# Rotary causal attention with a relu-squared feed-forward before and after it

A Trainium2 kernel in raw Bass, and a series of changes to it. Each change is traced through the code, then its result is given.

`ffn_phase` runs twice over eight 512-token chunks, and `attention_phase` between them runs eight head groups of four query chunks, each chunk over its 128-key blocks. In attention the tensor engine's `find` fills the halves of `m_ps`; the vector engine reduces them to row maxima, negates them in three bf16 parts, and the turned parts are loaded as extra rows of `qT`, so that `scores` are already shifted. The scalar engine exponentiates `s_ps` into `probs`, gpsimd zeroes the masked diagonal, `products` accumulates in `o_ps`, and the sums are turned through `t_ps` and normalised. The search for maxima runs ahead of the scores in numbered slots, 40 per head group, some of them inside the preceding group. Within a phase, order between engines is kept by semaphore counts, and a few semaphores start with free credits such as `FREE_P`, `FREE_S` and `FREE_M`.

## The inputs

The reference program's inputs, by name, type and shape:

~~~text
L0_attn_x: float32 [2, 2048, 256]
L0_attn_Wq: float32 [256, 256]
L0_attn_Wk: float32 [256, 256]
L0_attn_Wv: float32 [256, 256]
L0_attn_bv: float32 [256]
L0_attn_Wo: float32 [256, 256]
L0_attn_bo: float32 [256]
L0_ffn_W_fc: float32 [1024, 256]
L0_ffn_W_proj: float32 [256, 1024]
~~~

## The kernel

This version passes the check below. Parts that the changes do not touch are left out, as marked.

~~~python
import concourse.bass as bass
from concourse import mybir
from contextlib import ExitStack
F32 = mybir.dt.float32
F32R = mybir.dt.float32r
BF16 = mybir.dt.bfloat16
ALU = mybir.AluOpType
ACT = mybir.ActivationFunctionType
AX = mybir.AxisListType
P = 128
E = 256
EC = E // P
F = 1024
FC = F // P
B = 2
S = 2048
TOK = B * S
CH = 512
T = CH // P
NC = TOK // CH
H = 16
D = 16
G = 4
NG = H // G
EPS = 1e-5
BETA = 0.9
THRESHOLD = 1.0
STEPS = 5
HB = 3
LAG = 2
QS, KS = (0, 0, 1, 1, 0, 2), (0, 1, 0, 1, 2, 0)
NT = len(QS)
KR = NT * D
KC = KR + 3
NEG = -3.0e38
def ffn_phase(nc, first, src, dst, w, io):
    tag = "a" if first else "c"
    with ExitStack() as ctx:
        def sb(name, shape, dt=F32):
            return ctx.enter_context(nc.sbuf_tensor(f"{name}_{tag}", shape, dt))
        def pb(name, shape, dt=F32):
            return ctx.enter_context(nc.psum_tensor(f"{name}_{tag}", shape, dt))
        def sem(name):
            return ctx.enter_context(nc.semaphore(f"{name}_{tag}"))
        PN = 3 * E if first else E
# ... lines 46 to 96 left out
        CONSTS = 16 * (4 if first else 2)
        SP = 3 * (STEPS - 1) + 1
        def rows(ap, c):
            return ap[bass.ds(c * CH, CH), :].rearrange("(t p) e -> p t e", p=P)
        def pipeline(eng, body):
            lo, hi, end = (3, NC - 1, NC + 2) if first else (2, NC - 1, NC + 1)
            def at(it, n):
                body(it, n + 1 < NC, n < NC, 1 <= n <= NC, first and n >= 2)
# ... lines 105 to 112 left out
        def _(sp):
            sp.dma_start(ident[:, :], w["ident"]).then_inc(s["const_in"], 16)
            sp.dma_start(bias[:, :], w["bv" if first else "bo"].partition_broadcast(P)).then_inc(s["const_in"], 16)
            if first:
                for tab, name in ((cosb, "cos"), (sinb, "sin")):
# ... lines 118 to 126 left out
            def body(it, pre, ffn, post, tail):
                if pre:
                    if first:
                        sp.wait_ge(s["pre_norm"], it + 1)
                    else:
                        sp.wait_ge(s["xb_done"], it + 1)
                        sp.wait_ge(s["a_T"], it + 1)
                        sp.dma_start(ain[:, :, :], rows(io["attn"], it + 1)).then_inc(s["a_in"], 16)
                    sp.dma_start(xin[:, :, :], rows(src, it + 1)).then_inc(s["x_in"], 16)
                if post:
                    m = it - 1
                    sp.wait_ge(s["sum_done"], m + 1)
                    sp.dma_start(rows(dst, m), xsum[:, :, :]).then_inc(s["sum_out"], 16)
                if first and ffn:
                    sp.dma_start(xres[:, :, :], rows(src, it)).then_inc(s["res_in"], 16)
                if tail:
                    j = it - 2
                    sp.wait_ge(s["fill_evac"], 6 * j + 6)
                    for a in range(3):
                        sp.dma_start(io["qkT"][a].rearrange("(k p) n -> p k n", p=P)[:, :, bass.ds(j * CH, CH)],
                                     qkT[:, a, :, :]).then_inc(s["qkT_out"], 16)
                if first and post:
                    sp.wait_ge(s["v_evac"], it)
                    sp.dma_start(rows(io["v"], it - 1), v[:, :, :]).then_inc(s["v_out"], 16)
# ... lines 151 to 157 left out
            def std(which, c, l):
                act.wait_ge(s[which + "_var"], c + 1)
                act.activation(l[:, 1, :], l[:, 0, :], ACT.Sqrt).then_inc(s[which + "_std"], 1)
            def high(which, c, hi):
                act.wait_ge(s[which + "_T"], c + 1)
                act.activation(hi[:, :, :], tps[:, :, :], ACT.Copy).then_inc(s[which + "_hi"], 1)
# ... lines 164 to 169 left out
            def body(it, pre, ffn, post, tail):
                j = it - 2
                for f in range(FC):
                    if ffn:
                        n = it * FC + f
                        act.wait_ge(s["up_done"], n + 1)
                        if f >= 2 or post:
                            act.wait_ge(s["sq_done"], n - 1)
                        act.activation(relu[:, f % 2, :], ups[:, f % 2, :], ACT.Relu).then_inc(s["relu_done"], 1)
                        act.wait_ge(s["relu_done"], n + 1)
                        if f >= HB or post:
                            act.wait_ge(s["down_done"], n - HB + 1)
                        act.activation(h_hi[:, f % HB, :], relu[:, f % 2, :], ACT.Square).then_inc(s["hi_done"], 1)
                    if first and post and f == 3:
                        std("mid", it - 1, mln)
                    if first and pre and f == 4:
                        std("pre", it + 1, ln)
                    if tail and f == 4:
                        act.wait_ge(s["rope_done"], 2 * T * (j + 1))
                        act.wait_ge(s["fill_done"], 6 * j)
                        act.activation(parts[:, 0, :, :], rq[:, :, :], ACT.Copy).then_inc(s["p0_done"], 1)
                    if tail and f == 5:
                        act.wait_ge(s["rest_done"], j + 1)
                        act.activation(parts[:, 1, :, :], rest[:, :, :], ACT.Copy).then_inc(s["p1_done"], 1)
                    if first and post and f == 6:
                        act.wait_ge(s["qk_done"], T * (it - 1))
                        high("mid", it - 1, mT_hi)
                    if not first and pre and f == 3:
                        act.wait_ge(s["o_done"], it + 1)
                        act.wait_ge(s["a_T"], it + 2)
                        act.activation(mT_hi[:, :, :], tps[:, :, :], ACT.Copy).then_inc(s["a_hi"], 1)
                    if not first and pre and f == 6:
                        std("pre", it + 1, ln)
                if pre:
                    act.wait_ge(s["up_done"], FC * it + FC)
                    high("pre", it + 1, xT_hi)
                if tail:
                    parts_evac(j, 0)
                if ffn:
                    act.wait_ge(s["down_done"], FC * it + FC)
                    act.wait_ge(s["spike"], SP * it)
                    act.activation(y[:, :, :], yps[:, :, :], ACT.Copy).then_inc(s["y_evac"], 1)
                if tail:
                    for k in range(1, 6):
                        parts_evac(j, k)
                if first and post:
                    for t in range(T):
                        act.wait_ge(s["qk_done"], T * (it - 1) + t + 1)
                        if t == 0:
                            act.wait_ge(s["rope_done"], 2 * T * (it - 1))
                        act.activation(qk[:, t, :], gps[:, t % 2, :], ACT.Copy).then_inc(s["qk_evac"], 1)
# ... lines 221 to 232 left out
        def _(dve):
# ... lines 234 to 303 left out
            def body(it, pre, ffn, post, tail):
                j = it - 2
                for f in range(FC):
                    if ffn:
                        n = it * FC + f
                        dve.wait_ge(s["sq_done"], n + 1)
                        dve.wait_ge(s["hi_done"], n + 1)
                        if f >= HB or post:
                            dve.wait_ge(s["down_done"], n - HB + 1)
                        dve.tensor_tensor(h_lo[:, f % HB, :], hsq[:, f % 2, :], h_hi[:, f % HB, :].bitcast(F32),
                                          ALU.subtract).then_inc(s["lo_done"], 1)
                    if first:
                        if post and f == 2:
                            sum_(it - 1)
                            dve.wait_ge(s["sum_done"], it)
                            norm_stats("mid", it - 1, xsum, mstats, mmv, mln)
                        if post and f == 3:
                            norm("mid", it - 1, xsum, xm, mmv, mln)
                        if pre and f == 4:
                            dve.wait_ge(s["x_in"], 16 * (it + 2))
                            norm_stats("pre", it + 1, xin, stats, mv, ln)
                        if pre and f == 5:
                            norm("pre", it + 1, xin, xn, mv, ln)
                        if tail and f == 4:
                            dve.wait_ge(s["p0_done"], j + 1)
                            dve.tensor_tensor(rest[:, :, :], rq[:, :, :], parts[:, 0, :, :], ALU.subtract)\
                               .then_inc(s["rest_done"], 1)
                        if tail and f == 5:
                            dve.wait_ge(s["p1_done"], j + 1)
                            dve.tensor_tensor(parts[:, 2, :, :], rest[:, :, :], parts[:, 1, :, :], ALU.subtract)\
                               .then_inc(s["p2_done"], 1)
                        if post and f == 6:
                            low("mid", it - 1, mT_hi, mT_lo)
                    else:
                        if post and f < 5:
                            spikes(it - 1, 3 * f, min(3 * f + 3, SP))
                        if pre and f == 3:
                            low("a", it + 1, mT_hi, mT_lo)
                        if pre and f == 5:
                            attn_sum(it + 1)
                            norm_stats("pre", it + 1, x2, stats, mv, ln)
                        if pre and f == 6:
                            norm("pre", it + 1, x2, xn, mv, ln)
                        if post and f == 7:
                            sum_(it - 1)
                if pre:
                    low("pre", it + 1, xT_hi, xT_lo)
                if first and ffn:
                    spikes(it, 0, SP)
                if first and post:
                    dve.wait_ge(s["v_done"], it)
                    dve.wait_ge(s["v_out"], 16 * (it - 1))
                    dve.tensor_tensor(v[:, :, :], tps[:, :, :].rearrange("p c (t e) -> p (c t) e", e=E),
                                      bias[:, :].unsqueeze(1).broadcast_to([P, T, E]), ALU.add)\
                       .then_inc(s["v_evac"], 1)
            for i, (st, hi, lo) in enumerate(split):
                dve.wait_ge(s["w_hi"], i + 1)
                dve.tensor_tensor(lo, st, hi.bitcast(F32), ALU.subtract).then_inc(s["w_lo"], 1)
            if first:
                dve.wait_ge(s["x_in"], 16)
                norm_stats("pre", 0, xin, stats, mv, ln)
                norm("pre", 0, xin, xn, mv, ln)
            else:
                low("a", 0, mT_hi, mT_lo)
                attn_sum(0)
# ... lines 369 to 373 left out
        def _(pool):
            def rope(j, t):
# ... lines 376 to 378 left out
                def table(tab):
                    return tab[:, bass.ds(T * j + t, 1), :, :].rearrange("p o k i -> p (o k) i").unsqueeze(2)\
                        .broadcast_to([P, 2, H, D // 2])
                for n, (half, tab) in enumerate(((0, cosb), (1, sinb), (0, sinb), (1, cosb))):
                    pool.tensor_tensor(prod[:, n, :].rearrange("p (k h i) -> p k h i", k=2, h=H), x[:, :, :, :, half],
                                       table(tab), ALU.mult).then_inc(s["rope_mul"], 1)
                pool.wait_ge(s["rope_mul"], 4 * (T * j + t + 1))
                if t == 0:
                    pool.wait_ge(s["rest_done"], j)
                p4 = prod[:, :, :].rearrange("p n (h i) -> p n h i", i=D // 2)
                pool.tensor_tensor(o[:, :, :, 0], p4[:, 0], p4[:, 1], ALU.subtract).then_inc(s["rope_done"], 1)
                pool.tensor_tensor(o[:, :, :, 1], p4[:, 2], p4[:, 3], ALU.add).then_inc(s["rope_done"], 1)
                pool.wait_ge(s["rope_done"], 2 * (T * j + t + 1))
# ... lines 392 to 407 left out
            def body(it, pre, ffn, post, tail):
                for f in range(FC):
                    if ffn:
                        n = it * FC + f
                        pool.wait_ge(s["relu_done"], n + 1)
                        if f >= 2 or post:
                            pool.wait_ge(s["lo_done"], n - 1)
                        pool.tensor_tensor(hsq[:, f % 2, :], relu[:, f % 2, :], relu[:, f % 2, :], ALU.mult)\
                            .then_inc(s["sq_done"], 1)
                    if tail and f < T:
                        rope(it - 2, f)
                    if not first and f == 0:
                        keep(it, ffn, post)
                    if not first and pre and f == 1:
                        add_bias(it + 1)
            pool.wait_ge(s["const_in"], CONSTS)
            if first:
                pool.wait_ge(s["w_lo"], 3)
            else:
                add_bias(0)
            pipeline(pool, body)
        @block.tensor
        def _(pe):
            def up(it, f, post):
                n = it * FC + f
                if f == 0:
                    pe.wait_ge(s["pre_evac"], it + 1)
                if f >= 2 or post:
                    pe.wait_ge(s["relu_done"], n - 1)
                for i, (wt, x, c) in enumerate([(a, b, c) for c in range(EC) for a, b in
                                                ((up_hi, xT_hi), (up_hi, xT_lo), (up_lo, xT_hi))]):
                    last = pe.matmul(ups[:, f % 2, :], wt[:, c, f * P:(f + 1) * P], x[:, c, :],
                                     start=(i == 0), stop=(i == 3 * EC - 1))
                last.then_inc(s["up_done"], 1)
            def down(it, f):
# ... lines 443 to 445 left out
                for c in range(EC):
                    for i, (wt, h) in enumerate(((down_hi, h_hi), (down_hi, h_lo), (down_lo, h_hi))):
                        last = pe.matmul(yps[:, c, :], wt[:, f, c * P:(c + 1) * P], h[:, f % HB, :],
                                         start=(f == 0 and i == 0), stop=(f == FC - 1 and i == 2))
# ... lines 450 to 455 left out
            def count_turn(c, pre):
                pe.wait_ge(s["spike"], SP * (c + 1))
                pe.wait_ge(s["sum_done"], c)
                if first:
                    pe.wait_ge(s["qk_evac"], T * c)
                elif pre:
                    pe.wait_ge(s["x2_done"], c + 3)
                for t in range(T):
# ... lines 464 to 480 left out
            def project(out, t, c0, c1):
                for i, (wt, x, c) in enumerate([(a, b, c) for c in range(EC) for a, b in
                                                ((proj_hi, mT_hi), (proj_hi, mT_lo), (proj_lo, mT_hi))]):
                    last = pe.matmul(out, x[:, c, t * P:(t + 1) * P], wt[:, c, c0:c1],
                                     start=(i == 0), stop=(i == 3 * EC - 1))
                return last
            def attn_turn(c):
                pe.wait_ge(s["a_in"], 16 * (c + 1))
                pe.wait_ge(s["pre_evac"], c)
                turn(ain, "a_T")
# ... lines 491 to 497 left out
            def body(it, pre, ffn, post, tail):
                j, m = it - 2, it - 1
                for f in range(FC):
                    if ffn:
                        up(it, f, post)
                    if first and post and f == 2:
                        count_turn(m, pre)
                    if first and post and f == 5:
                        pe.wait_ge(s["mid_norm"], it)
                        pe.wait_ge(s["v_evac"], m)
                        if ffn:
                            pe.wait_ge(s["pre_evac"], it + 1)
                        turn(xm, "mid_T")
                    if not first and pre and f == 2:
                        attn_turn(it + 1)
                    if not first and pre and f == 4:
                        attn_out(it + 1, post)
                    if not first and post and f == 6:
                        count_turn(m, pre)
                    if ffn and f >= LAG:
                        down(it, f - LAG)
                if pre:
                    pe.wait_ge(s["pre_norm"], it + 2)
                    if first:
                        pe.wait_ge(s["mid_evac"], it)
                    else:
                        pe.wait_ge(s["a_evac"], it + 2)
                    turn(xn, "pre_T")
                if ffn:
                    down(it, FC - 2)
                if tail:
                    fill(j, 0, post)
                if ffn:
                    down(it, FC - 1)
                if tail:
                    fill(j, 1)
                if first and post:
                    pe.wait_ge(s["mid_evac"], it)
                    if pre:
                        pe.wait_ge(s["pre_evac"], it + 2)
                    for t in range(T):
                        last = project(tps[:, t // 2, (t % 2) * E:(t % 2 + 1) * E], t, 2 * E, 3 * E)
                        if tail and t % 2 == 1:
                            fill(j, 2 + t // 2)
                    last.then_inc(s["v_done"], 1)
                    if tail:
                        fill(j, 4)
                        fill(j, 5)
                    for t in range(T):
                        if t < 2:
                            if tail:
                                pe.wait_ge(s["fill_evac"], 6 * j + 5 + t)
                        else:
                            pe.wait_ge(s["qk_evac"], T * m + t - 1)
                        if t == 0:
                            pe.wait_ge(s["sum_done"], it)
                        project(gps[:, t % 2, :], t, 0, 2 * E).then_inc(s["qk_done"], 1)
                elif tail:
                    for k in range(2, 6):
                        fill(j, k)
# ... lines 558 to 566 left out
def attention_phase(nc, w, io):
    with ExitStack() as ctx:
        def sb(name, shape, dt=F32):
            return ctx.enter_context(nc.sbuf_tensor(name, shape, dt))
        def pb(name, shape, dt=F32):
            return ctx.enter_context(nc.psum_tensor(name, shape, dt))
        def sem(name):
            return ctx.enter_context(nc.semaphore(name))
        KB = S // P
        NJ = S // CH
        PAIRS = B * NG // 2
        PBUF = 4
        VW = 32
        qT = [sb(f"qT{p}", [P, NJ, G, CH], BF16) for p in range(2)]
        kT = [sb(f"kT{p}", [P, G, S], BF16) for p in range(2)]
        v_in = [sb(f"v_in{p}", [P, KB, G * D]) for p in range(2)]
        v_w = [sb(f"v_w{p}", [P, KB, G, VW]) for p in range(2)]
        probs = sb("probs", [P, PBUF, G, CH])
        ident, identb = sb("ident_b", [P, P]), sb("identb_b", [P, P], BF16)
        mask, maskb = sb("mask_b", [P, P]), sb("maskb", [P, P], BF16)
        maxes = sb("maxes", [P, G, T, NJ])
        negmax, negrest = sb("negmax", [P, G * T]), sb("negrest", [P, G * T])
        negparts = sb("negparts", [P, P // (G * T), G * T], BF16)
        shiftT = sb("shiftT", [3 * G * T, P], BF16)
        osum = sb("osum", [P, CH])
        denom = sb("denom", [P, T * G])
        att = sb("att", [P, T, G * D])
        s_ps = [pb(f"s_ps{p}", [P, 2, CH]) for p in range(2)]
        m_ps = pb("m_ps", [P, 2, CH])
        o_ps = pb("o_ps", [P, CH])
        t_ps = pb("t_ps", [P, CH])
        const_in, const_ok, ones_ok = sem("const_in_b"), sem("const_ok_b"), sem("ones_ok")
        qk_in = [sem(f"qk_in{p}") for p in range(2)]
        vs_in = [sem(f"vs_in{p}") for p in range(2)]
        v_ready, s_done, exp_done, diag_done, pv_done = (sem(n) for n in (
            "v_ready", "s_done", "exp_done", "diag_done", "pv_done"))
        max_done, max_read, neg_done, neg_step, neg_turned, neg_out, shift_in = (sem(n) for n in (
            "max_done", "max_read", "neg_done", "neg_step", "neg_turned", "neg_out", "shift_in"))
        neg_zero = sem("neg_zero")
        passed = sem("passed_b")
        o_read, o_turned, denom_done, att_done, att_out = (sem(n) for n in (
            "o_read", "o_turned", "denom_done", "att_done", "att_out"))
        def step_no(n, j):
            return NJ * n + j
        def exp_units(n, j, i):
            return 80 * n + 4 * j * (j + 1) + 2 * i
        def key_blocks(n, j, i):
            return 40 * n + 2 * j * (j + 1) + i
        SLOTS = NJ * (NJ + 1) * T // 2
        UNITS = [(j, t, h, k, CH if k < j else P * (t + 1))
                 for j in range(NJ) for t in range(T) for h in range(G) for k in range(j + 1)]
        MAX_FROM, MAX_TO = -18, 21
        def place_units():
            cost = [u[4] + 110 for u in UNITS]
            room = []
            for s in range(MAX_FROM, MAX_TO):
                j, b = [(j, b) for j in range(NJ) for b in range(T * j + T)][s % SLOTS]
                room.append(1 + T - max(0, b - T * j))
            slots, done, full, u = {}, 0, 0, 0
            for s, r in zip(range(MAX_FROM, MAX_TO), room):
                full += r * sum(cost) / sum(room)
                slots[s] = []
                while u < len(UNITS) and (done + cost[u] / 2 <= full):
                    slots[s].append(u)
                    done += cost[u]
                    u += 1
            assert u == len(UNITS)
            return slots
        unit_slots = place_units()
        found = [max(s for s in unit_slots for u in unit_slots[s] if UNITS[u][0] == m) for m in range(NJ)]
        TURN, OUT = 1, 2
        turn_slots = {f + TURN: m for m, f in enumerate(found)}
        out_slots = {f + OUT: m for m, f in enumerate(found)}
        SUM = 3
        sum_slots = [2 * j * (j + 1) + SUM for j in range(NJ)]
        def due(slots, s):
            return [(ahead, slots[x]) for ahead, x in ((0, s), (1, s - SLOTS)) if x in slots]
        def turns_before_sum(j):
            return sum(x <= sum_slots[j] for x in turn_slots) + sum(SLOTS + x <= sum_slots[j] for x in turn_slots)
        def sums_before_turn(m):
            x = found[m] + TURN
            return sum(y < x for y in sum_slots) - sum(y >= x + SLOTS for y in sum_slots) - 1
        LOADS = 16 * NT * (NJ + 1)
        FREE_P, FREE_S, FREE_M = PBUF, 2, 2
        def wait(eng, sem, value):
            if not isinstance(value, int) or value > 0:
                eng.wait_ge(sem, value)
        def preceding(dn, j):
            return (dn, j - 1) if j else (dn - 1, NJ - 1)
        def exists(i, dn):
            return not isinstance(i, int) or 2 * i + dn < B * NG
        def steps(eng, body):
            turn = [(dn, j) for dn in range(2) for j in range(NJ)][2:] + [(2, 0), (2, 1)]
            body(0, 0, 0, False)
            body(0, 0, 1, False)
            with eng.Fori(0, PAIRS - 1) as i:
                for dn, j in turn:
                    body(i, dn, j, False)
            for dn, j in turn[:-2]:
                body(PAIRS - 1, dn, j, (dn, j) == (1, NJ - 1))
        def place(i, dn):
            i, dn = i + dn // 2, dn % 2
            return (i // 2) * S, ((i % 2) * 2 + dn) * (G * D)
        block = ctx.enter_context(nc.Block())
        @block.sync
        def _(sp):
            sp.dma_start(ident[:, :], w["ident"]).then_inc(const_in, 16)
            sp.dma_start(mask[:, :], w["mask"]).then_inc(const_in, 16)
            def load(i, dn, terms):
                tok, row = place(i, dn)
                p = dn % 2
                for m in terms:
                    q, k = (io["qkT"][a, bass.ds(row + first, G * D), bass.ds(tok, S)] for a, first in
                            ((QS[m], 0), (KS[m], E)))
                    for j in range(NJ):
                        sp.dma_start(qT[p][D * m:D * (m + 1), j, :, :],
                                     q[:, j * CH:(j + 1) * CH].rearrange("(h d) t -> d h t", d=D))\
                          .then_inc(qk_in[p], 16)
                    sp.dma_start(kT[p][D * m:D * (m + 1), :, :], k.rearrange("(h d) t -> d h t", d=D))\
                      .then_inc(qk_in[p], 16)
                    if m == 0:
                        sp.dma_start(v_in[p][:, :, :], io["v"][bass.ds(tok, S), bass.ds(row, G * D)]
                                     .rearrange("(k p) n -> p k n", p=P)).then_inc(vs_in[p], 16)
            def shift(i, dn, j):
                n = 2 * i + dn
                sp.wait_ge(neg_out, step_no(n, j) + 1)
                for a in range(3):
                    sp.dma_start(qT[dn % 2][KR + a:KR + a + 1, j, :, :],
                                 shiftT[a * G * T:(a + 1) * G * T, :]).then_inc(shift_in, 16)
            def body(i, dn, j, final):
                n = 2 * i + dn
                if j < 3 and exists(i, dn + 1):
                    if j == 0 and (dn > 0):
                        sp.wait_ge(s_done, exp_units(n, 0, 0))
                        sp.wait_ge(v_ready, n)
                    load(i, dn + 1, (2 * j, 2 * j + 1))
                for b in range(T * j + T):
                    if b == SUM and (dn, j) != (0, 0):
                        store(i, *preceding(dn, j))
                    for ahead, m in due(out_slots, key_blocks(0, j, b)):
                        if exists(i, dn + ahead):
                            shift(i, dn + ahead, m)
                if final:
                    store(i, dn, j)
# ... lines 711 to 715 left out
            load(0, 0, range(NT))
            for x in range(MAX_FROM, 0):
                if x in out_slots:
                    shift(0, 0, out_slots[x])
            steps(sp, body)
            sp.wait_ge(att_out, 16 * NJ * B * NG)
        @block.gpsimd
        def _(pool):
            for p in range(2):
                pool.memset(kT[p][KR:KC, :, :], 1.0).then_inc(ones_ok, 1)
                pool.wait_ge(ones_ok, 3 * p + 1)
                pool.memset(v_w[p][:, :, :, :], 0.0).then_inc(ones_ok, 1)
                pool.wait_ge(ones_ok, 3 * p + 2)
                pool.memset(v_w[p][:, :, :, D:D + 1], 1.0).then_inc(ones_ok, 1)
                pool.wait_ge(ones_ok, 3 * p + 3)
            def body(i, dn, j, final):
                n = 2 * i + dn
                for a in range(T):
                    pool.wait_ge(exp_done, FREE_S + exp_units(n, j, T * j + a + 1))
                    tile = probs[:, (T * j + a) % PBUF, :, P * a:P * (a + 1)]
                    pool.sem_inc(passed, 1)
                    pool.affine_select(out=tile, in_=tile, compare_op=ALU.is_ge, fill=0.0, base=0,
                                       pattern=[[0, G], [1, P]], channel_multiplier=-1).then_inc(diag_done, 1)
            steps(pool, body)
        @block.scalar
        def _(act):
            act.sem_inc(exp_done, FREE_S)
            act.wait_ge(const_in, 32)
            act.activation(identb[:, :], ident[:, :], ACT.Copy).then_inc(const_ok, 1)
            act.activation(maskb[:, :], mask[:, :], ACT.Copy).then_inc(const_ok, 1)
            def widen(i, dn):
                act.wait_ge(vs_in[dn % 2], 16 * (i + dn // 2 + 1))
                act.activation(v_w[dn % 2][:, :, :, 0:D].rearrange("p k h d -> p (k h) d"),
                               v_in[dn % 2][:, :, :].rearrange("p k (h d) -> p (k h) d", d=D), ACT.Copy)\
                    .then_inc(v_ready, 1)
            def read_sum(i, dn, j):
                n = 2 * i + dn
                act.wait_ge(pv_done, FREE_P + key_blocks(n, j, T * j + T))
                act.wait_ge(o_turned, step_no(n, j))
                act.activation(osum[:, :], o_ps[:, :], ACT.Copy).then_inc(o_read, 1)
            def body(i, dn, j, final):
                n = 2 * i + dn
                for b in range(T * j + T):
                    off = max(0, b - T * j) * P
                    act.wait_ge(pv_done, key_blocks(n, j, b) + 1)
                    for hp in range(2):
                        act.wait_ge(s_done, exp_units(n, j, b) + hp + 1)
                        act.activation(probs[:, b % PBUF, 2 * hp:2 * hp + 2, off:CH], s_ps[hp][:, :, off:CH], ACT.Exp)\
                           .then_inc(exp_done, 1)
                    if b == 1 and (dn, j) != (0, 0):
                        read_sum(i, *preceding(dn, j))
                if j == 1 and exists(i, dn + 1):
                    widen(i, dn + 1)
                if final:
                    read_sum(i, dn, j)
            act.wait_ge(ones_ok, 6)
            widen(0, 0)
            steps(act, body)
        @block.vector
        def _(dve):
            dve.sem_inc(max_read, FREE_M)
            dve.memset(negparts[:, :, :], 0.0).then_inc(neg_zero, 1)
            dve.wait_ge(neg_zero, 1)
            def unit(i, dn, u):
                n = 2 * i + dn
                j, t, h, k, width = UNITS[u]
                dve.wait_ge(max_done, len(UNITS) * n + u + 1)
                dve.tensor_reduce(maxes[:, h, t, k:k + 1], m_ps[:, u % 2, 0:width], AX.X, ALU.max)\
                   .then_inc(max_read, 1)
            def negate(i, dn, j):
                n = 2 * i + dn
                t = step_no(n, j)
                dve.wait_ge(max_read, FREE_M + len(UNITS) * n + 8 * (j + 1) * (j + 2))
                dve.tensor_reduce(negmax[:, :], maxes[:, :, :, 0:j + 1].rearrange("p h t k -> p (h t) k"), AX.X,
                                  ALU.max, negate=True).then_inc(neg_step, 1)
                dve.wait_ge(neg_step, 4 * t + 1)
                wait(dve, neg_turned, t)
                dve.tensor_copy(negparts[:, 0, :], negmax[:, :]).then_inc(neg_step, 1)
                dve.wait_ge(neg_step, 4 * t + 2)
                dve.tensor_tensor(negrest[:, :], negmax[:, :], negparts[:, 0, :], ALU.subtract).then_inc(neg_step, 1)
                dve.wait_ge(neg_step, 4 * t + 3)
                dve.tensor_copy(negparts[:, 1, :], negrest[:, :]).then_inc(neg_step, 1)
                dve.wait_ge(neg_step, 4 * t + 4)
                dve.tensor_tensor(negparts[:, 2, :], negrest[:, :], negparts[:, 1, :], ALU.subtract).then_inc(neg_done, 1)
            def send(i, dn, j):
                t = step_no(2 * i + dn, j)
                dve.wait_ge(neg_turned, t + 1)
                wait(dve, shift_in, 48 * t)
                dve.tensor_copy(shiftT[:, :], t_ps[:, 0:P // 2].bitcast(BF16)[0:3 * G * T, :]).then_inc(neg_out, 1)
            def normalise(i, dn, j):
                n = 2 * i + dn
                t = step_no(n, j)
                dve.wait_ge(o_turned, t + 1)
                sums = t_ps[:, :].rearrange("p (g w) -> p g w", w=VW)
                dve.reciprocal(denom[:, :].unsqueeze(2), sums[:, :, D:D + 1]).then_inc(denom_done, 1)
                dve.wait_ge(denom_done, t + 1)
                dve.wait_ge(att_out, 16 * t)
                dve.tensor_tensor(att[:, :, :].rearrange("p t (h d) -> p (t h) d", d=D), sums[:, :, 0:D],
                                  denom[:, :].unsqueeze(2).broadcast_to([P, T * G, D]), ALU.mult)\
                   .then_inc(att_done, 1)
            def slot(i, dn, x, ahead):
                for u in unit_slots.get(x, []):
                    unit(i, dn + ahead, u)
                    if u + 1 == len(UNITS) or UNITS[u + 1][0] > UNITS[u][0]:
                        negate(i, dn + ahead, UNITS[u][0])
                if x in out_slots:
                    send(i, dn + ahead, out_slots[x])
            def body(i, dn, j, final):
                for b in range(T * j + T):
                    x = key_blocks(0, j, b)
                    slot(i, dn, x, 0)
                    if exists(i, dn + 1):
                        slot(i, dn, x - SLOTS, 1)
                    if b == SUM and (dn, j) != (0, 0):
                        normalise(i, *preceding(dn, j))
                if final:
                    normalise(i, dn, j)
            for x in range(MAX_FROM, 0):
                slot(0, 0, x, 0)
            steps(dve, body)
        @block.tensor
        def _(pe):
            pe.sem_inc(pv_done, FREE_P)
            def find(i, dn, u):
                n = 2 * i + dn
                j, t, h, k, width = UNITS[u]
                if u == 0:
                    pe.wait_ge(qk_in[dn % 2], LOADS * (i + dn // 2 + 1))
                pe.wait_ge(max_read, len(UNITS) * n + u + 1)
                q = qT[dn % 2][0:KR, j, h, t * P:(t + 1) * P]
                mm = pe.matmul(m_ps[:, u % 2, 0:width], q, kT[dn % 2][0:KR, h, k * CH:k * CH + width],
                               start=True, stop=(k < j))
                if k == j:
                    mm = pe.matmul(m_ps[:, u % 2, width - P:width], identb[:, :], maskb[:, :], start=False, stop=True)
                mm.then_inc(max_done, 1)
            def turn_max(i, dn, j):
                n = 2 * i + dn
                wait(pe, att_done, NJ * n + sums_before_turn(j))
                wait(pe, neg_out, step_no(n, j))
                pe.wait_ge(neg_done, step_no(n, j) + 1)
                pe.transpose(t_ps[:, 0:P // 2].bitcast(BF16), negparts[:, :, :].rearrange("p a c -> p (a c)"),
                             identb[:, :]).then_inc(neg_turned, 1)
            def turn_sum(i, dn, j, final=False):
                n = 2 * i + dn
                wait(pe, att_done, step_no(n, j))
                turned = NJ * (n + (j + 1) // NJ) + turns_before_sum((j + 1) % NJ)
                if exists(i, dn + 1):
                    pe.wait_ge(neg_out, turned)
                else:
                    pe.wait_ge(neg_out, min(turned, NJ * B * NG))
                pe.wait_ge(o_read, step_no(n, j) + 1)
                for t in range(T):
                    mm = pe.transpose(t_ps[:, t * P:(t + 1) * P], osum[:, t * P:(t + 1) * P], ident[:, :])
                mm.then_inc(o_turned, 1)
            def scores(i, dn, j, b, hp):
                n = 2 * i + dn
                off = max(0, b - T * j) * P
                if b == 0 and hp == 0:
                    pe.wait_ge(shift_in, 48 * (step_no(n, j) + 1))
                pe.wait_ge(exp_done, exp_units(n, j, b) + hp + 1)
                for h in range(2):
                    mm = pe.matmul(s_ps[hp][:, h, off:CH], kT[dn % 2][0:KC, 2 * hp + h, b * P:(b + 1) * P],
                                   qT[dn % 2][0:KC, j, 2 * hp + h, off:CH], start=True, stop=True)
                mm.then_inc(s_done, 1)
            def products(i, dn, j, b, half):
                n = 2 * i + dn
                off = max(0, b - T * j) * P
                if half == 0 and b == 0:
                    pe.wait_ge(o_read, step_no(n, j))
                    if j == 0:
                        pe.wait_ge(v_ready, n + 1)
                if half == 0 and b < T * j:
                    pe.wait_ge(exp_done, FREE_S + exp_units(n, j, b + 1))
                elif half == 0:
                    pe.wait_ge(diag_done, T * step_no(n, j) + b - T * j + 1)
                cut = CH if b == 0 else max(off, CH // 2)
                start, end = (off, cut) if half == 0 else (cut, CH)
                if start < end:
                    for h in range(G):
                        mm = pe.matmul(o_ps[VW * h:VW * (h + 1), start:end], v_w[dn % 2][:, b, h, :],
                                       probs[:, b % PBUF, h, start:end], start=(b == 0), stop=(b == T * j + T - 1))
                    if end == CH:
                        mm.then_inc(pv_done, 1)
            def body(i, dn, j, final):
                last = T * j + T
                for b in range(last):
                    x = key_blocks(0, j, b)
                    aheads = (0, 1) if exists(i, dn + 1) else (0,)
                    units = [(ahead, u) for ahead in aheads for u in unit_slots.get(x - SLOTS * ahead, [])]
                    turns = [(ahead, m) for ahead, m in due(turn_slots, x) if ahead in aheads]
                    def some(quarter):
                        for ahead, u in units[len(units) * quarter // 4:len(units) * (quarter + 1) // 4]:
                            find(i, dn + ahead, u)
                    some(0)
                    scores(i, dn, j, b, 0)
                    some(1)
                    scores(i, dn, j, b, 1)
                    some(2)
                    for ahead, m in turns:
                        turn_max(i, dn + ahead, m)
                    for half in range(2):
                        if b >= 2:
                            products(i, dn, j, b - 2, half)
                        elif (dn, j) != (0, 0):
                            pdn, pj = preceding(dn, j)
                            products(i, pdn, pj, T * pj + T - 2 + b, half)
                        if half == 0:
                            some(3)
                    if b == SUM and (dn, j) != (0, 0):
                        turn_sum(i, *preceding(dn, j))
                if final:
                    for b in (last - 2, last - 1):
                        for half in range(2):
                            products(i, dn, j, b, half)
                    turn_sum(i, dn, j, True)
            pe.wait_ge(const_ok, 2)
            pe.wait_ge(ones_ok, 6)
            for x in range(MAX_FROM, 0):
                for u in unit_slots[x]:
                    find(0, 0, u)
                if x in turn_slots:
                    turn_max(0, 0, turn_slots[x])
            steps(pe, body)
def build(nc, x, w, out):
    x1 = nc.dram_tensor("x1", (TOK, E), F32, kind="Internal").ap()
    v = nc.dram_tensor("v_tok", (TOK, E), F32, kind="Internal").ap()
    qkT = nc.dram_tensor("qkT_parts", (3, 2 * E, TOK), BF16, kind="Internal").ap()
    attn = nc.dram_tensor("attn_tok", (TOK, E), F32, kind="Internal").ap()
    ffn_phase(nc, True, x, x1, w, {"v": v, "qkT": qkT})
    attention_phase(nc, w, {"v": v, "qkT": qkT, "attn": attn})
    ffn_phase(nc, False, x1, out, w, {"attn": attn})
def kernel(L0_attn_x, L0_attn_Wq, L0_attn_Wk, L0_attn_Wv, L0_attn_bv, L0_attn_Wo, L0_attn_bo, L0_ffn_W_fc,
           L0_ffn_W_proj):
    import numpy as np
    import concourse.bacc as bacc
    from concourse.bass_utils import run_bass_kernel_spmd
    f32 = np.float32
# ... lines 953 to 955 left out
    def table(t):
        return np.tile(np.concatenate([t * scale, t], axis=1).astype(f32), (B, 1))
# ... lines 958 to 969 left out
    }
    arrays = {k: np.ascontiguousarray(a) for k, a in arrays.items()}
    nc = bacc.Bacc("TRN2", target_bir_lowering=False, num_devices=1)
    w = {k: nc.dram_tensor(f"in_{k}", a.shape, F32, kind="ExternalInput").ap() for k, a in arrays.items()}
    out = nc.dram_tensor("out", (TOK, E), F32, kind="ExternalOutput").ap()
    build(nc, w["x"], w, out)
    r = run_bass_kernel_spmd(nc, [{f"in_{k}": a for k, a in arrays.items()}], core_ids=[0])
    return r.results[0]["out"].reshape(B, S, E)
~~~

## The check

Each version is built for the chip and then run in the instruction-level simulator with its race detector on. The run must end, and the outputs must be finite and agree with the reference within bounds. A version can fail by a data race (a PSUM bank conflict among them), a semaphore race, a deadlock, NaN or inf, wrong values, a read of memory that it has not written, or a refusal by the build. The simulator fills memory that was never written with NaN and refuses most reads of bytes that still belong to an earlier tile.

## Change 1, to the kernel above

~~~diff
--- before.py
+++ after.py
@@ -877,25 +877,21 @@
                     mm = pe.matmul(s_ps[hp][:, h, off:CH], kT[dn % 2][0:KC, 2 * hp + h, b * P:(b + 1) * P],
                                    qT[dn % 2][0:KC, j, 2 * hp + h, off:CH], start=True, stop=True)
                 mm.then_inc(s_done, 1)
-            def products(i, dn, j, b, half):
+            def products(i, dn, j, b):
                 n = 2 * i + dn
                 off = max(0, b - T * j) * P
-                if half == 0 and b == 0:
+                if b == 0:
                     pe.wait_ge(o_read, step_no(n, j))
                     if j == 0:
                         pe.wait_ge(v_ready, n + 1)
-                if half == 0 and b < T * j:
+                if b < T * j:
                     pe.wait_ge(exp_done, FREE_S + exp_units(n, j, b + 1))
-                elif half == 0:
+                else:
                     pe.wait_ge(diag_done, T * step_no(n, j) + b - T * j + 1)
-                cut = CH if b == 0 else max(off, CH // 2)
-                start, end = (off, cut) if half == 0 else (cut, CH)
-                if start < end:
-                    for h in range(G):
-                        mm = pe.matmul(o_ps[VW * h:VW * (h + 1), start:end], v_w[dn % 2][:, b, h, :],
-                                       probs[:, b % PBUF, h, start:end], start=(b == 0), stop=(b == T * j + T - 1))
-                    if end == CH:
-                        mm.then_inc(pv_done, 1)
+                for h in range(G):
+                    mm = pe.matmul(o_ps[VW * h:VW * (h + 1), off:CH], v_w[dn % 2][:, b, h, :],
+                                   probs[:, b % PBUF, h, off:CH], start=(b == 0), stop=(b == T * j + T - 1))
+                mm.then_inc(pv_done, 1)
             def body(i, dn, j, final):
                 last = T * j + T
                 for b in range(last):
@@ -913,20 +909,17 @@
                     some(2)
                     for ahead, m in turns:
                         turn_max(i, dn + ahead, m)
-                    for half in range(2):
-                        if b >= 2:
-                            products(i, dn, j, b - 2, half)
-                        elif (dn, j) != (0, 0):
-                            pdn, pj = preceding(dn, j)
-                            products(i, pdn, pj, T * pj + T - 2 + b, half)
-                        if half == 0:
-                            some(3)
+                    if b >= 2:
+                        products(i, dn, j, b - 2)
+                    elif (dn, j) != (0, 0):
+                        pdn, pj = preceding(dn, j)
+                        products(i, pdn, pj, T * pj + T - 2 + b)
+                    some(3)
                     if b == SUM and (dn, j) != (0, 0):
                         turn_sum(i, *preceding(dn, j))
                 if final:
                     for b in (last - 2, last - 1):
-                        for half in range(2):
-                            products(i, dn, j, b, half)
+                        products(i, dn, j, b)
                     turn_sum(i, dn, j, True)
             pe.wait_ge(const_ok, 2)
             pe.wait_ge(ones_ok, 6)
~~~

The two column halves of `products` become one matmul per head over `off:CH`, and `some(3)` moves after it. Two things are to be checked: whether `pv_done` still rises once per key block, after all four heads have written `o_ps`, and whether the waits of `products` can all be met before the units of `some(3)` are issued.

The loop `for h in range(G)` writes the four 32-row strips `VW * h:VW * (h + 1)` of `o_ps`, and `mm.then_inc(pv_done, 1)` after it hangs on head 3's matmul. The Trainium skill (TensorE: Matmul & The Clock Gate) states that matmuls complete in program order, so the increment follows all four heads. At `b == 0`, `off` is 0, so the `start` matmul covers all 512 columns of its strip. A step has 4j + 4 blocks and a group 40, as `key_blocks` counts: one rise per block.

Each call serves the block two slots back. Its `exp_done` or `diag_done` rests on scores issued two slots earlier, and with `FREE_P` = 4 the `pv_done` wait of those exponentials needs products only through four blocks before them. `o_read` comes from `read_sum` at `b == 1`, which needs the preceding step's last products, issued at b = 0 and 1, and a `turn_sum` of an earlier slot, itself behind that slot's `some(3)`. `v_ready` comes from `widen` after `vs_in`. No wait rests on the current `some(3)`.

Verdict: it passes the check.

Result: the version passed the check.

## Change 2, on top of change 1

~~~diff
--- before.py
+++ after.py
@@ -867,16 +867,17 @@
                 for t in range(T):
                     mm = pe.transpose(t_ps[:, t * P:(t + 1) * P], osum[:, t * P:(t + 1) * P], ident[:, :])
                 mm.then_inc(o_turned, 1)
-            def scores(i, dn, j, b, hp):
+            def scores(i, dn, j, b):
                 n = 2 * i + dn
                 off = max(0, b - T * j) * P
-                if b == 0 and hp == 0:
+                if b == 0:
                     pe.wait_ge(shift_in, 48 * (step_no(n, j) + 1))
-                pe.wait_ge(exp_done, exp_units(n, j, b) + hp + 1)
-                for h in range(2):
-                    mm = pe.matmul(s_ps[hp][:, h, off:CH], kT[dn % 2][0:KC, 2 * hp + h, b * P:(b + 1) * P],
-                                   qT[dn % 2][0:KC, j, 2 * hp + h, off:CH], start=True, stop=True)
-                mm.then_inc(s_done, 1)
+                for hp in range(2):
+                    pe.wait_ge(exp_done, exp_units(n, j, b) + hp + 1)
+                    for h in range(2):
+                        mm = pe.matmul(s_ps[hp][:, h, off:CH], kT[dn % 2][0:KC, 2 * hp + h, b * P:(b + 1) * P],
+                                       qT[dn % 2][0:KC, j, 2 * hp + h, off:CH], start=True, stop=True)
+                    mm.then_inc(s_done, 1)
             def products(i, dn, j, b):
                 n = 2 * i + dn
                 off = max(0, b - T * j) * P
@@ -896,38 +897,30 @@
                 last = T * j + T
                 for b in range(last):
                     x = key_blocks(0, j, b)
-                    aheads = (0, 1) if exists(i, dn + 1) else (0,)
-                    units = [(ahead, u) for ahead in aheads for u in unit_slots.get(x - SLOTS * ahead, [])]
-                    turns = [(ahead, m) for ahead, m in due(turn_slots, x) if ahead in aheads]
-                    def some(quarter):
-                        for ahead, u in units[len(units) * quarter // 4:len(units) * (quarter + 1) // 4]:
-                            find(i, dn + ahead, u)
-                    some(0)
-                    scores(i, dn, j, b, 0)
-                    some(1)
-                    scores(i, dn, j, b, 1)
-                    some(2)
-                    for ahead, m in turns:
-                        turn_max(i, dn + ahead, m)
+                    scores(i, dn, j, b)
+                    slot(i, dn, x, 0)
+                    if exists(i, dn + 1):
+                        slot(i, dn, x - SLOTS, 1)
                     if b >= 2:
                         products(i, dn, j, b - 2)
                     elif (dn, j) != (0, 0):
                         pdn, pj = preceding(dn, j)
                         products(i, pdn, pj, T * pj + T - 2 + b)
-                    some(3)
                     if b == SUM and (dn, j) != (0, 0):
                         turn_sum(i, *preceding(dn, j))
                 if final:
                     for b in (last - 2, last - 1):
                         products(i, dn, j, b)
                     turn_sum(i, dn, j, True)
+            def slot(i, dn, x, ahead):
+                for u in unit_slots.get(x, []):
+                    find(i, dn + ahead, u)
+                if x in turn_slots:
+                    turn_max(i, dn + ahead, turn_slots[x])
             pe.wait_ge(const_ok, 2)
             pe.wait_ge(ones_ok, 6)
             for x in range(MAX_FROM, 0):
-                for u in unit_slots[x]:
-                    find(0, 0, u)
-                if x in turn_slots:
-                    turn_max(0, 0, turn_slots[x])
+                slot(0, 0, x, 0)
             steps(pe, body)
 def build(nc, x, w, out):
     x1 = nc.dram_tensor("x1", (TOK, E), F32, kind="Internal").ap()
~~~

On the tensor engine both score halves now come first in a key block, then that block's units and turns through a new `slot`, then `products`. Two things are to be checked: whether the `shift_in` count awaited in `scores` is reachable without units issued after it, and whether `find` and `turn_max` keep an order that the vector engine's `slot` can follow.

`found` is [-15, -8, 5, 20], so steps 0 to 3 are turned at slots -14, -7, 6, 21 and sent at -13, -6, 7, 22, while their first blocks are slots 0, 4, 12, 24. After each `send`, `shift` issues three DMAs of 16, the 48 per step that `scores` awaits at `b == 0`. Every send slot is below its step's first slot, so all units and turns it needs are already issued. The `exp_done` waits need the previous block's exponentials, whose `pv_done` wait reaches four blocks further back, and a `read_sum` ahead of them in the queue needs products and turns of earlier slots. The count is reachable.

Both engines' `slot` functions walk the same `unit_slots`, ahead 0 before ahead 1. A group's units fill slots -18 to 20 and the next group's begin at slot 22, so they never interleave. `find` waits for `max_read` u + 1 with two credits, so unit u - 2 has left its half of `m_ps`. `negate` runs in slot `found`, `turn_max` one slot later, `send` one after that. In slot 7 `turn_sum` awaits three `neg_out`, and the third `send` stands before `normalise` there.

Verdict: it passes the check.

Result: the version passed the check.

## Change 3, to the kernel above

~~~diff
--- before.py
+++ after.py
@@ -584,7 +584,7 @@
         probs = sb("probs", [P, PBUF, G, CH])
         ident, identb = sb("ident_b", [P, P]), sb("identb_b", [P, P], BF16)
         mask, maskb = sb("mask_b", [P, P]), sb("maskb", [P, P], BF16)
-        maxes = sb("maxes", [P, G, T, NJ])
+        maxes = sb("maxes", [P, 2, G, T, NJ])
         negmax, negrest = sb("negmax", [P, G * T]), sb("negrest", [P, G * T])
         negparts = sb("negparts", [P, P // (G * T), G * T], BF16)
         shiftT = sb("shiftT", [3 * G * T, P], BF16)
@@ -615,7 +615,7 @@
         SLOTS = NJ * (NJ + 1) * T // 2
         UNITS = [(j, t, h, k, CH if k < j else P * (t + 1))
                  for j in range(NJ) for t in range(T) for h in range(G) for k in range(j + 1)]
-        MAX_FROM, MAX_TO = -18, 21
+        MAX_FROM, MAX_TO = -20, 20
         def place_units():
             cost = [u[4] + 110 for u in UNITS]
             room = []
@@ -633,18 +633,31 @@
             assert u == len(UNITS)
             return slots
         unit_slots = place_units()
-        found = [max(s for s in unit_slots for u in unit_slots[s] if UNITS[u][0] == m) for m in range(NJ)]
-        TURN, OUT = 1, 2
-        turn_slots = {f + TURN: m for m, f in enumerate(found)}
-        out_slots = {f + OUT: m for m, f in enumerate(found)}
+        NEG_OPS = 5
+        def vector_items():
+            items, pending = {}, []
+            for s in sorted(unit_slots):
+                items[s] = []
+                for u in unit_slots[s]:
+                    items[s].append(("unit", u))
+                    if u + 1 == len(UNITS) or UNITS[u + 1][0] > UNITS[u][0]:
+                        pending = [(UNITS[u][0], k) for k in range(NEG_OPS)]
+                    if pending:
+                        items[s].append(("negate", pending.pop(0)))
+            items[s] += [("negate", x) for x in pending]
+            return items
+        vector_slots = vector_items()
+        found = [max(s for s in vector_slots if ("negate", (m, NEG_OPS - 1)) in vector_slots[s]) for m in range(NJ)]
         SUM = 3
         sum_slots = [2 * j * (j + 1) + SUM for j in range(NJ)]
+        turn_slots = {f + 1: m for m, f in enumerate(found)}
+        out_slots = {x if x % SLOTS in sum_slots else x + 1: m for x, m in turn_slots.items()}
         def due(slots, s):
             return [(ahead, slots[x]) for ahead, x in ((0, s), (1, s - SLOTS)) if x in slots]
         def turns_before_sum(j):
             return sum(x <= sum_slots[j] for x in turn_slots) + sum(SLOTS + x <= sum_slots[j] for x in turn_slots)
         def sums_before_turn(m):
-            x = found[m] + TURN
+            x = found[m] + 1
             return sum(y < x for y in sum_slots) - sum(y >= x + SLOTS for y in sum_slots) - 1
         LOADS = 16 * NT * (NJ + 1)
         FREE_P, FREE_S, FREE_M = PBUF, 2, 2
@@ -780,23 +793,29 @@
                 n = 2 * i + dn
                 j, t, h, k, width = UNITS[u]
                 dve.wait_ge(max_done, len(UNITS) * n + u + 1)
-                dve.tensor_reduce(maxes[:, h, t, k:k + 1], m_ps[:, u % 2, 0:width], AX.X, ALU.max)\
+                dve.tensor_reduce(maxes[:, j % 2, h, t, k:k + 1], m_ps[:, u % 2, 0:width], AX.X, ALU.max)\
                    .then_inc(max_read, 1)
-            def negate(i, dn, j):
+            def negate(i, dn, j, k):
                 n = 2 * i + dn
                 t = step_no(n, j)
-                dve.wait_ge(max_read, FREE_M + len(UNITS) * n + 8 * (j + 1) * (j + 2))
-                dve.tensor_reduce(negmax[:, :], maxes[:, :, :, 0:j + 1].rearrange("p h t k -> p (h t) k"), AX.X,
-                                  ALU.max, negate=True).then_inc(neg_step, 1)
-                dve.wait_ge(neg_step, 4 * t + 1)
-                wait(dve, neg_turned, t)
-                dve.tensor_copy(negparts[:, 0, :], negmax[:, :]).then_inc(neg_step, 1)
-                dve.wait_ge(neg_step, 4 * t + 2)
-                dve.tensor_tensor(negrest[:, :], negmax[:, :], negparts[:, 0, :], ALU.subtract).then_inc(neg_step, 1)
-                dve.wait_ge(neg_step, 4 * t + 3)
-                dve.tensor_copy(negparts[:, 1, :], negrest[:, :]).then_inc(neg_step, 1)
-                dve.wait_ge(neg_step, 4 * t + 4)
-                dve.tensor_tensor(negparts[:, 2, :], negrest[:, :], negparts[:, 1, :], ALU.subtract).then_inc(neg_done, 1)
+                if k == 0:
+                    dve.wait_ge(max_read, FREE_M + len(UNITS) * n + 8 * (j + 1) * (j + 2))
+                    dve.tensor_reduce(negmax[:, :], maxes[:, j % 2, :, :, 0:j + 1].rearrange("p h t k -> p (h t) k"), AX.X,
+                                      ALU.max, negate=True).then_inc(neg_step, 1)
+                elif k == 1:
+                    dve.wait_ge(neg_step, 4 * t + 1)
+                    wait(dve, neg_turned, t)
+                    dve.tensor_copy(negparts[:, 0, :], negmax[:, :]).then_inc(neg_step, 1)
+                elif k == 2:
+                    dve.wait_ge(neg_step, 4 * t + 2)
+                    dve.tensor_tensor(negrest[:, :], negmax[:, :], negparts[:, 0, :], ALU.subtract).then_inc(neg_step, 1)
+                elif k == 3:
+                    dve.wait_ge(neg_step, 4 * t + 3)
+                    dve.tensor_copy(negparts[:, 1, :], negrest[:, :]).then_inc(neg_step, 1)
+                else:
+                    dve.wait_ge(neg_step, 4 * t + 4)
+                    dve.tensor_tensor(negparts[:, 2, :], negrest[:, :], negparts[:, 1, :], ALU.subtract)\
+                       .then_inc(neg_done, 1)
             def send(i, dn, j):
                 t = step_no(2 * i + dn, j)
                 dve.wait_ge(neg_turned, t + 1)
@@ -814,10 +833,11 @@
                                   denom[:, :].unsqueeze(2).broadcast_to([P, T * G, D]), ALU.mult)\
                    .then_inc(att_done, 1)
             def slot(i, dn, x, ahead):
-                for u in unit_slots.get(x, []):
-                    unit(i, dn + ahead, u)
-                    if u + 1 == len(UNITS) or UNITS[u + 1][0] > UNITS[u][0]:
-                        negate(i, dn + ahead, UNITS[u][0])
+                for kind, what in vector_slots.get(x, []):
+                    if kind == "unit":
+                        unit(i, dn + ahead, what)
+                    else:
+                        negate(i, dn + ahead, *what)
                 if x in out_slots:
                     send(i, dn + ahead, out_slots[x])
             def body(i, dn, j, final):
~~~

`negate` is split into five operations interleaved with later units, `maxes` gains a second buffer, and the search window and the turn and out slots are recomputed. Two things are to be checked: whether no unit writes the `maxes` buffer that a pending `negate` still reads, and whether each `send` precedes any `normalise` whose `turn_sum` awaits its `neg_out`.

`vector_items` places operation 0 of `negate` right after a step's last unit and one more after each following unit: step 0's five follow units 15 to 19. Units 16 to 19 belong to step 1 and write `maxes[:, 1]`, while operation 0 reads `maxes[:, 0]`. Buffer 0 is next written by step 2, from unit 48. Before that, operation 1 waits for `neg_step` 4t + 1, the completion of operation 0. Step 3's leftovers end slot 19, and the next group starts at slot 20 in buffer 0, which step 3 does not use. No unit overwrites a pending read.

Forty slots hold 176 of room, 495.6 of cost each. Operation 4 of steps 0 to 2 follows units 19, 51 and 99, so `found` is [-16, -9, 4, 19]. Turns fall at -15, -8, 5, 20, which modulo 40 miss [3, 7, 15, 27], so sends fall at -14, -7, 6, 21. `turns_before_sum` gives 2, 3, 3, 5. Sends made by slots 3, 7, 15, 27 also number 2, 3, 3, 5, the fifth being the next group's at 26. Each `send` is ahead of the `normalise` concerned.

Verdict: it passes the check.

Result: the version passed the check.

## Change 4, on top of change 3

This one passes the check and is taken as given; later changes start from it.

~~~diff
--- before.py
+++ after.py
@@ -615,7 +615,7 @@
         SLOTS = NJ * (NJ + 1) * T // 2
         UNITS = [(j, t, h, k, CH if k < j else P * (t + 1))
                  for j in range(NJ) for t in range(T) for h in range(G) for k in range(j + 1)]
-        MAX_FROM, MAX_TO = -20, 20
+        MAX_FROM, MAX_TO = -18, 21
         def place_units():
             cost = [u[4] + 110 for u in UNITS]
             room = []
~~~

## Change 5, on top of change 4

~~~diff
--- before.py
+++ after.py
@@ -648,16 +648,17 @@
             return items
         vector_slots = vector_items()
         found = [max(s for s in vector_slots if ("negate", (m, NEG_OPS - 1)) in vector_slots[s]) for m in range(NJ)]
+        TURN, OUT = 1, 2
+        turn_slots = {f + TURN: m for m, f in enumerate(found)}
+        out_slots = {f + OUT: m for m, f in enumerate(found)}
         SUM = 3
         sum_slots = [2 * j * (j + 1) + SUM for j in range(NJ)]
-        turn_slots = {f + 1: m for m, f in enumerate(found)}
-        out_slots = {x if x % SLOTS in sum_slots else x + 1: m for x, m in turn_slots.items()}
         def due(slots, s):
             return [(ahead, slots[x]) for ahead, x in ((0, s), (1, s - SLOTS)) if x in slots]
         def turns_before_sum(j):
             return sum(x <= sum_slots[j] for x in turn_slots) + sum(SLOTS + x <= sum_slots[j] for x in turn_slots)
         def sums_before_turn(m):
-            x = found[m] + 1
+            x = found[m] + TURN
             return sum(y < x for y in sum_slots) - sum(y >= x + SLOTS for y in sum_slots) - 1
         LOADS = 16 * NT * (NJ + 1)
         FREE_P, FREE_S, FREE_M = PBUF, 2, 2
~~~

`out_slots` becomes `found` plus two for every step, without the case for turns in `sum_slots`; `turn_slots` keeps its values under the name `TURN`. Two things are to be checked: whether `sums_before_turn` still gives the `att_done` count that frees `t_ps`, and whether every `neg_out` that `turn_sum` awaits is sent before the vector engine waits for that sum in `normalise`.

Operation 4 of `negate` for steps 0 to 2 follows units 19, 51 and 99. With 39 slots and 172 of room these lie in slots -14, -7 and 6, and step 3 ends in 20. Turns are then at -13, -6, 7 and 21. `sums_before_turn` gives -2, -1, 0 and 2. Step 2's turn at slot 7 follows the sum of slot 3 and precedes the sum of its own slot, so 4n is the number of sums read from `t_ps` by then; the other three match likewise. This place holds.

`out_slots` is now -12, -5, 8 and 22. In step (0, 1), slot 7 is both step 2's turn and `b == SUM`. The tensor engine issues `turn_max` for step 2, then `turn_sum(0, 0, 0)`, whose `turned` is `turns_before_sum(1)`: -13, -6 and 7 make 3. Only two sends have run, so it waits for `neg_out` 3.

The third `send` belongs to slot 8. On the vector queue slot 7 ends with `normalise`, which waits for `o_turned` 1, and that blocked `turn_sum` is the first to add to it. The tensor engine awaits a `send` behind `normalise`, and `normalise` awaits the tensor engine: a closed circle.

Verdict: it deadlocks.

Result: the version deadlocked.

~~~text
DeadlockException: Deadlock detected!
simulate(): machine quiescent with 8 timeline(s) still parked — deadlock:
  Core 0: PE waits for DVE, DVE waits for PE.
  The program has branches, so an instruction said to be still to come may never run.
  Core 0: PE is stuck at I-8109 (EventSemaphore, just before kernel.py:889): neg_out (Sem177) is 2 and must be >= 3. DVE I-5621 (TensorCopy, kernel.py:824) would add 1, but comes 9 instructions after I-5605, where DVE is stuck; 13 more instructions would add to it.
  Core 0: DVE is stuck at I-5605 (Reciprocal, kernel.py:830): o_turned (Sem182) is 0 and must be >= 1. PE I-8113 (Matmult, kernel.py:889) would add 1, but comes 4 instructions after I-8109, where PE is stuck; 15 more instructions would add to it.
[cut]
~~~
